# A change to a kernel

A Trainium2 kernel in raw Bass. Each change is traced through the code before it is run; then its result is given, and at the end why.

## The inputs

From the reference program:

~~~python
kernel_name = 'mk_conv_seq_d2_conv_nhwc768_r4_295d19'
~~~

The reference program's inputs, by name, type and shape:

~~~text
x: float32 [1, 48, 48, 192]
L0_conv_qkv_w: float32 [192, 576]
L0_conv_qkv_b: float32 [576]
L0_conv_proj_w: float32 [192, 192]
L0_conv_proj_b: float32 [192]
L0_conv_rel_pos_h: float32 [95, 16]
L0_conv_rel_pos_w: float32 [95, 16]
L0_conv_ln1_g: float32 [192]
L0_conv_ln1_b: float32 [192]
L0_conv_ln2_g: float32 [192]
L0_conv_ln2_b: float32 [192]
L0_conv_mlp_w1: float32 [192, 768]
L0_conv_mlp_b1: float32 [768]
L0_conv_mlp_w2: float32 [768, 192]
L0_conv_mlp_b2: float32 [192]
L1_conv_g1: float32 [192]
L1_conv_be1: float32 [192]
L1_conv_g2: float32 [192]
L1_conv_be2: float32 [192]
L1_conv_w1: float32 [8, 24, 24, 2]
L1_conv_b1: float32 [8, 24, 2]
L1_conv_w2: float32 [8, 24, 24, 2]
L1_conv_b2: float32 [8, 24, 2]
L1_conv_fc1_w: float32 [192, 768]
L1_conv_fc1_b: float32 [768]
L1_conv_fc2_w: float32 [768, 192]
L1_conv_fc2_b: float32 [192]
~~~

## The kernel

This version passes the check below. Parts that the changes do not touch are left out, as marked.

~~~python
from contextlib import ExitStack
import concourse.bass as bass
from concourse import mybir
F32 = mybir.dt.float32
F16 = mybir.dt.float16
ALU = mybir.AluOpType
ACT = mybir.ActivationFunctionType
AX = mybir.AxisListType.X
ds = bass.ds
S = 48
N = S * S
C = 192
C2 = C // 2
NH = 12
HD = C // NH
SCALE = HD ** -0.5
T = 96
NT = N // T
CT = 4
NC = NT // CT
CW = CT * T
# ... lines 22 to 30 left out
GT = KT // NQ
GU = GT * MP
LEAD = 15
H3 = 3
OR = 6
OT = S // OR
KF = S // 2 + 1
NB = 8
BS = C // NB
R3 = S // 3
NV = 9
QR = 3 * HD + 4 * R3
# ... lines 43 to 48 stand in the diff
    for c in range(NC):
        body(c, c + 1 < NC)
def wait_used(eng, sem, count):
    if not (isinstance(count, int) and count <= 0):
        eng.wait_ge(sem, count)
def norm_chunk(dve, nc, src, stats, mv, rstd, dst, sem, n, dst_free, beside_root=lambda: None):
    dve.nop(nofuse=True)
    for t in range(CT):
        ins = nc.vector.bn_stats(stats[:, t, :], src[:, t, :])
    ins.then_inc(sem["stats"], 1)
    dve.wait_ge(sem["stats"], n + 1)
    dve.nop(nofuse=True)
    for t in range(CT):
        ins = nc.vector.bn_aggr(mv[:, t, :], stats[:, t, :])
    ins.then_inc(sem["mean"], 1)
    dve.wait_ge(sem["mean"], n + 1)
    nc.vector.tensor_scalar(rstd[:, 0, :], mv[:, :, 1], EPS, None, ALU.add).then_inc(sem["var"], 1)
    beside_root()
    dve.wait_ge(sem["rstd"], n + 1)
    dst_free()
    for t in range(CT):
        ins = nc.vector.tensor_scalar(dst[:, t, :], src[:, t, :], mv[:, t, 0:1], rstd[:, 1, t:t + 1],
                                      ALU.subtract, ALU.mult)
    ins.then_inc(sem["out"], 1)
def norm_root(pool, nc, rstd, sem, n):
    pool.wait_ge(sem["var"], n + 1)
    nc.gpsimd.tensor_tensor(rstd[:, 1, :], rstd[:, 0, :], rstd[:, 2, :], ALU.pow).then_inc(sem["rstd"], 1)
def build(nc, d, out):
    ctx = ExitStack()
    with ctx:
        def sb(name, shape, dt=F32, where=ctx):
            return where.enter_context(nc.sbuf_tensor(name, shape, dt))
        def sem(name):
            return ctx.enter_context(nc.semaphore(name))
        def norm_sems(name):
            return {k: sem(f"{name}_{k}") for k in ("stats", "mean", "var", "rstd", "out")}
# ... lines 85 to 88 left out
        u1_d = nc.dram_tensor("u1_d", (S, 2, KF, C), F32).ap()
# ... lines 90 to 96 left out
        attn = sb("attn", [T, NT, C])
        v_all = sb("v_all", [128, NH, KT, HD])
        w_qkv = sb("w_qkv", [C2 + 1, 2, 3 * C])
        w_proj = sb("w_proj", [C2 + 1, 2, C])
        w_up = [sb("w_up0", [C2, 2, 2, HID], F16)]
        w_dn = [sb("w_dn0", [128, 2, HM, C], F16)]
        b_up = [sb(f"b_up{i}", [128, HM]) for i in range(2)]
        gain = [sb(f"gain{i}", [C2, 2]) for i in range(3)]
        shift = [sb(f"shift{i}", [C2, 2]) for i in range(3)]
        rows = sb("rows", [128, 4, C])
        ident = sb("ident", [128, 128])
        mask = sb("mask", [2 * S, 3])
        sel = sb("sel", [128, 2, HD + 1])
# ... lines 110 to 119 stand in the diff
        xh2 = [sb(f"xh{i}", [T, CT, C]) for i in range(2)]
        stats = sb("stats", [T, CT, 6])
        mv = sb("mv", [T, CT, 2])
        rstd = sb("rstd", [T, 3, CT])
        khlw = sb("khlw", [C2, 2, 2, 2, CW], F16)
        mx_p = sb("mx_p", [128, KT, MP])
        mx = sb("mx", [128, KT])
        mneg = sb("mneg", [GT, 128], F16)
        rden = sb("rden", [T, 2 * CT])
        half_of = sb("half_of", [2 * S, 2])
        with ExitStack() as r:
# ... lines 131 to 134 left out
            xin2 = [xin, sb("xin1", [T, CT, C], F32, r)]
        with ExitStack() as r:
            stage = [[sb(f"stage_{part}{i}", [2 * S, H3, N], F16, r) for part in ("hi", "lo")] for i in range(2)]
        with ExitStack() as r:
            x1 = sb("x1", [T, NT, C], F32, r)
            xnt_all = sb("xnt_all", [C2, NC, 2, 2, CW], F16, r)
            r3 = sb("r3", [T, NT, C], F32, r)
# ... lines 142 to 145 left out
        spare = sb("spare", [128, 2 * N], F16)
        with ExitStack() as r:
            stage.append([sb(f"stage_{part}2", [2 * S, H3, N], F16, r) for part in ("hi", "lo")])
        with ExitStack() as r:
            q96 = [sb(f"q96_{k}", [2 * S, 2, H3, N], F16, r) for k in ("h", "w")]
            stat = [sb(f"stat{i}", [2 * S, S, 2 * S], F16, r) for i in range(2)]
        with ExitStack() as r:
            v_ext = sb("v_ext", [128, 2, KT, 32], F32, r)
            prob = sb("prob", [128, 4, QW], F32, r)
            o_sb = sb("o_sb", [128, 2, CW], F32, r)
            w_up_f = [sb(f"w_up_f{i}", [C2, 2, HID], F32, r) for i in range(2)]
# ... lines 157 to 168 stand in the diff
        u_sb = sb("u_sb", [4 * KF, CT, C])
        w_up.append(sb("w_up1", [C2, 2, 2, HID], F16))
# ... lines 171 to 177 stand in the diff
        consts = sem("consts")
        sel_in = sem("sel_in")
        fw_zero = sem("fw_zero")
        fw_neg = sem("fw_neg")
        w_mlp_in = sem("w_mlp_in")
        w_scaled = sem("w_scaled")
        w_hi = sem("w_hi")
        w_pair = sem("w_pair")
        x_hi = sem("x_hi")
        x_lo = sem("x_lo")
        exponent = sem("exponent")
# ... lines 189 to 243 left out
        up0 = {k: sem(f"mlp0_{k}") for k in ("up_ps", "act", "hi", "lo", "dn_ps", "sum")}
        up1 = {k: sem(f"mlp1_{k}") for k in ("up_ps", "act", "hi", "lo", "dn_ps", "sum")}
        ln3 = norm_sems("ln3")
        h1_mul = sem("h1_mul")
        h1_ok = sem("h1_ok")
        r3_ok = sem("r3_ok")
        fw_ps = sem("fw_ps")
        u_ok = sem("u_ok")
        u_out = sem("u_out")
        f_in_ok = [sem("f_in0"), sem("f_in1")]
        fh_ps = sem("fh_ps")
# ... lines 255 to 261 stand in the diff
        fo_ok = sem("fo_ok")
        fi_ps = sem("fi_ps")
        fu_ok = sem("fu_ok")
        fu_out = sem("fu_out")
        u2_in = sem("u2_in")
        iw_ps = sem("iw_ps")
        x3_ok = sem("x3_ok")
        x3b_ok = sem("x3b_ok")
        x3_out = sem("x3_out")
        x3t_in = [sem("x3t_in0"), sem("x3t_in1")]
        ln4 = norm_sems("ln4")
# ... lines 273 to 276 left out
        x_t = d["x"].rearrange("(t p) c -> p t c", p=T)
        NCONST = [0]
        FIRST = 16 * 5
        def load(eng, dst, src):
            eng.dma_start(dst, src, allow_slow_non_contiguous=True).then_inc(consts, 16)
            NCONST[0] += 16
        def load_weights(eng):
            load(eng, w_proj[C2:C2 + 1, 1, :], d["L0_conv_proj_b"].rearrange("(o c) -> o c", o=1))
            load(eng, w_proj[0:C2, :, :], d["L0_conv_proj_w"].rearrange("(k p) n -> p k n", p=C2))
            for i, bu in enumerate(("L0_conv_mlp_b1", "L1_conv_fc1_b")):
                load(eng, b_up[i][:, :], d[bu].rearrange("(m p) -> p m", p=128))
            load(eng, gain[1][:, :], d["L0_conv_ln2_g"].rearrange("(k p) -> p k", p=C2))
            load(eng, shift[1][:, :], d["L0_conv_ln2_b"].rearrange("(k p) -> p k", p=C2))
            load(eng, gain[2][:, :], d["L1_conv_g2"].rearrange("(k p) -> p k", p=C2))
            load(eng, shift[2][:, :], d["L1_conv_be2"].rearrange("(k p) -> p k", p=C2))
            for i, nm in enumerate(("L0_conv_mlp_b2", "L1_conv_g1", "L1_conv_be1", "L1_conv_fc2_b")):
                load(eng, rows[:, i, :], d[nm].rearrange("(o c) -> o c", o=1).to_broadcast([128, C]))
        def load_transforms(eng):
# ... lines 295 to 312 stand in the diff
        def units(first, last):
            at = {x: [] for x in range(2 * STEPS)}
            for x in range(2 * STEPS):
                k = x // 6 * 5 + x % 6 + LEAD
                if x % 6 < 5:
                    if not (last and k // GU >= NQ - 1):
                        at[x].append(("max", k // GU + 1, k % GU))
                elif k % GU == GROUP_K and not (last and k // GU >= NQ):
                    at[x].append(("mt", k // GU, 0))
            for q in range(NQ):
                if not (first and q == 0):
                    at[2 * q * GS + 11].append(("out", q - 1, 0))
            return at
        def chunk_of(x, c):
            return x[:, ds(c, 1), :, :, :].rearrange("p o k l t -> p (o k) l t")
# ... lines 328 to 333 left out
        before = [("max", 0, k) for k in range(GU)] + [("max", 1, k) for k in range(LEAD)]
# ... lines 335 to 367 left out
        def _(sp):
            def load_x(c):
                wait_used(sp, ln1["out"], c - 1)
                sp.dma_start(xin2[c % 2][:, :, :], x_t[:, c * CT:(c + 1) * CT, :]).then_inc(x_in[c % 2], 16)
            def load_q96(k, c2):
                cols = slice(2 * c2 * CW, 2 * (c2 + 1) * CW)
                for r, part in enumerate((0, 1, 0)):
                    src = (kq_d[1, part], qw_d[part])[k][:, cols].rearrange("(x m) t -> m x t", m=2 * HD)
                    dst = q96[k][2 * HD * r:2 * HD * (r + 1), :, :, cols].rearrange("p g i t -> p (g i) t")
# ... lines 377 to 387 left out
            def load_table(i):
                table = (d["c_rel_h"], d["c_rel_w"])[i]
                sp.dma_start(rel[i][:, :, :].rearrange("p x y -> p (x y)"),
                             table[0:HD].rearrange("c x y -> c (x y)").unsqueeze(0)
                             .to_broadcast([6, HD, S * S])).then_inc(rel_in[i], 16)
# ... lines 393 to 400 left out
            sp.dma_start(mask[:, :], d["c_mask"][0:2 * HD, :].unsqueeze(0).to_broadcast([3, 2 * HD, 3]))\
# ... lines 402 to 423 left out
            def load_c(n, p, step=None):
                parts = [(qc[p][0:HD, :], kq_d[1, 0:1, ds(n * HD, HD), :]),
                         (kc[p][0:HD, :], kq_d[0, 0:1, ds(n * HD, HD), :])]
                for ab in range(2):
                    parts.append((qc[p][HD + ab * S:HD + (ab + 1) * S, :], rel_d[ab, ds(n, 1), :, 0, :]))
# ... lines 429 to 432 left out
            def load_k(n, p, step=None):
                for r, part in enumerate((0, 0, 1)):
                    if step is not None:
                        sp.wait_ge(s_ps, step + r)
                    sp.dma_start(ka[r * HD:(r + 1) * HD, p, :],
                                 kq_d[0, part:part + 1, ds(n * HD, HD), :].rearrange("o p t -> (o p) t"))\
                      .then_inc(k_in[p], 16)
            def load_qv(n, q, b, step=None):
                def rows(ab, i):
                    return rel_d[ab, ds(n, 1), i * R3:(i + 1) * R3, :, q * QW:(q + 1) * QW]\
                        .rearrange("o r h t -> (r h) o t").to_broadcast([2 * R3, 3, QW])
                v3 = qv[:, b, :, :].rearrange("p (i j) t -> p i j t", j=3)
                parts = [(qv[r * HD:(r + 1) * HD, b, :, :],
                          kq_d[1, part:part + 1, ds(n * HD, HD), q * QW:(q + 1) * QW]
                          .rearrange("o p t -> p o t").to_broadcast([HD, NV, QW]))
# ... lines 448 to 457 left out
            def m_through_dram(n, p, q, count):
# ... lines 459 to 462 left out
                sp.dma_start(qv[QR:QR + 1, b, :, :],
                             m_d[b:b + 1, :].unsqueeze(1).to_broadcast([1, NV, QW])).then_inc(qv_in[b], 16)
# ... lines 465 to 486 left out
            def store_rel(s, cols=slice(0, N), i0=0, i1=H3, done=None):
                first_head = 2 * H3 * (s // 2)
                heads = rel_d[s % 2, first_head + 2 * i0:first_head + 2 * i1]
                for hl in range(2):
                    sp.dma_start(heads[:, :, hl, cols].rearrange("(i e) r t -> (e r) i t", e=2),
                                 stage[(0, 2, 1, 1)[s]][hl][:, i0:i1, cols]).then_inc(done or q_out[s // 2], 16)
# ... lines 493 to 503 left out
            store_rel(0, slice(0, N // 2))
            sp.wait_ge(op_lo, op_done(2, 3))
            store_rel(2, slice(0, N // 2))
            sp.wait_ge(op_lo, op_done(0, OT - 1))
            store_rel(0, slice(N // 2, N))
            sp.wait_ge(op_lo, op_done(2, OT - 1))
            store_rel(2, slice(N // 2, N))
# ... lines 511 to 542 left out
            def load_xr(c):
                wait_used(sp, x1_ok, c)
                sp.dma_start(xin[:, :, :], x_t[:, ds(c * CT, CT), :]).then_inc(xr_in, 16)
            u1_t = u1_d.rearrange("(t a) r k c -> (a r k) t c", a=2)
            u2_t = u2_d.rearrange("(t a) r k c -> (a r k) t c", a=2)
            def store_u1(c):
                sp.wait_ge(u_ok, c + 1)
                sp.dma_start(u1_t[:, ds(c * CT, CT), :], u_sb[:, :, :]).then_inc(u_out, 16)
            def block0(c, more):
                if more:
                    load_xr(c + 1)
                if not is_at(c, 0):
                    store_u1(c - 1)
            load_xr(0)
            chunks(block0)
            store_u1(NC - 1)
# ... lines 559 to 566 stand in the diff
                    sp.dma_start(u2_d[:, r, ds(g * KG, KG), :],
                                 f_u[r * S:(r + 1) * S, :, :]).then_inc(fu_out, 16)
            f_load(0)
            f_load(1)
            for g in range(G):
                if g + 2 < G:
                    sp.wait_ge(fh_ps, g + 1)
                    f_load(g + 2)
                f_store(g)
            sp.wait_ge(fu_out, 32 * G)
            def load_u2(c):
                wait_used(sp, iw_ps, c)
                sp.dma_start(u_sb[:, :, :], u2_t[:, ds(c * CT, CT), :]).then_inc(u2_in, 16)
# ... lines 580 to 583 left out
            def to_wide_tiles(c):
                rows_c = x3_d[c * CW:(c + 1) * CW, :]
                sp.wait_ge(x3_ok, c + 1)
                sp.dma_start(rows_c.rearrange("(t p) c -> p t c", p=T), x1[:, ds(c * CT, CT), :]).then_inc(x3_out, 16)
# ... lines 588 to 603 left out
        def _(pool):
            nc.gpsimd.memset(rstd[:, 2, :], -0.5).then_inc(exponent, 1)
            pool.wait_ge(exponent, 1)
            for i in range(2):
                nc.gpsimd.memset(xnk[i][C2:C2 + 1, :, :], 1.0)
                ins = nc.gpsimd.memset(xnt[i][C2:C2 + 1, :, :], 1.0)
            ins.then_inc(ones_row, 1)
            pool.wait_ge(ones_row, 1)
            nc.gpsimd.memset(f_w[:, :, :, :, :], 0.0).then_inc(fw_zero, 1)
            def columns_first(c):
                wait_used(pool, kqw_out[c % 2], 32 * (c // 2))
                for i in range(2):
                    pool.wait_ge(kq_lo, 4 * c + 3 + i)
                    nc.gpsimd.tensor_copy(khlw[:, c % 2, i, :, :].rearrange("p l (w h) -> p l w h", w=S),
                                          khl[:, c % 2, 2 + i, :, :].rearrange("p l (h w) -> p l w h", w=S))\
# ... lines 619 to 624 stand in the diff
            pool.wait_ge(halves, 1)
            nc.gpsimd.tensor_copy(half_of[:, 1:2], mask[:, 0:1])
            nc.gpsimd.tensor_scalar(half_of[:, 0:1], mask[:, 0:1], -1.0, 1.0, ALU.mult, ALU.add).then_inc(halves, 1)
            for c in range(NC):
                if c + 2 < NC:
                    norm_root(pool, nc, rstd, ln1, c + 2)
                columns_first(c)
            pool.wait_ge(op_ps, 4 * OT)
            pool.wait_ge(q_first, 32)
            pool.wait_ge(q_rest, 32)
            nc.gpsimd.memset(v_ext[:, :, :, HD:HD + 1], 1.0)
# ... lines 636 to 640 left out
            def copy_v(n, p):
                nc.gpsimd.tensor_copy(v_ext[:, p, :, 0:HD],
                                      v_all[:, ds(n, 1), :, :].rearrange("p o j c -> p (o j) c")).then_inc(v_in, 1)
# ... lines 644 to 646 left out
            for w in w_up_f + w_dn_f:
                nc.gpsimd.tensor_scalar(w[:, :, :], w[:, :, :], WS, None, ALU.mult).then_inc(w_scaled, 1)
# ... lines 649 to 667 left out
            def bias_into(c, row, norm, done):
                pool.wait_ge(norm["out"], c + 1)
                x1_c = x1[:, ds(c * CT, CT), :]
                nc.gpsimd.tensor_tensor(x1_c, x1_c, rows[0:T, row:row + 1, :].to_broadcast([T, CT, C]),
                                        ALU.add).then_inc(done, 1)
            def block0(c, more):
                lo_of_hidden(c, up0, range(POOL_TILES))
                if more:
                    norm_root(pool, nc, rstd, ln2, c + 1)
                    bias_into(c + 1, 0, ln2, x1b_ok)
                if not is_at(c, 0):
                    skip(c - 1)
                norm_root(pool, nc, rstd, ln3, c)
            def skip(c):
                pool.wait_ge(h1_ok, c + 1)
                nc.gpsimd.tensor_tensor(r3[:, ds(c * CT, CT), :], h1[:, :, :], y_sb[:, :, :],
                                        ALU.add).then_inc(r3_ok, 1)
# ... lines 685 to 691 stand in the diff
                nc.gpsimd.tensor_tensor(x, x, rows[:, 3:4, :].to_broadcast([128, 3, C]), ALU.add).then_inc(x3b_ok, 1)
            def block1(c, more):
                if more:
                    norm_root(pool, nc, rstd, ln4, c + 1)
                pool.wait_ge(up1["lo"], (c + 1) * HM)
                bias_into_wide(c)
            norm_root(pool, nc, rstd, ln4, 0)
            chunks(block1)
# ... lines 700 to 706 stand in the diff
                                 scale=SCALE).then_inc(wk_ok, 1)
            def in_key_order(x):
                return x.rearrange("p (j a b) -> p a j b", j=3, b=R3)
            def gain_bias(c):
                act.wait_ge(t1_ps, c + 1)
                wait_used(act, v_ps, c - 1)
                for k in range(2):
                    nc.scalar.activation(xnt[c % 2][0:C2, k, :], ps[0:C2, k, 0:CW], ACT.Identity,
                                         bias=shift[0][:, k:k + 1], scale=gain[0][:, k:k + 1])
                    nc.scalar.activation(in_key_order(xnk[c % 2][0:C2, k, :]),
                                         ps[0:C2, k, 0:CW].rearrange("p (a j b) -> p a j b", j=3, b=R3),
                                         ACT.Identity, bias=shift[0][:, k:k + 1],
                                         scale=gain[0][:, k:k + 1]).then_inc(xnt_ok, 1)
            gain_bias(0)
            def table_hi(i):
                act.wait_ge(rel_in[i], 16)
                nc.scalar.activation(rel_hi[i][:, :, :], rel[i][:, :, :], ACT.Copy).then_inc(rel_h16, 1)
            def table(i, e):
                act.wait_ge(rel_pair, i + 1)
                act.wait_ge(halves, 2)
                nc.scalar.activation(stat[i][:, :, e * S:(e + 1) * S], rel_hi[i][:, :, :], ACT.Copy,
                                     scale=half_of[:, e:e + 1]).then_inc(stat_done, 1)
            for c in range(NC):
# ... lines 730 to 738 left out
                for i in range(4):
                    act.wait_ge(kq_ps, 4 * c + i + 1)
                    nc.scalar.activation(khl[:, c % 2, i, 0, :], ps[0:C2, 2 + i, 0:CW], ACT.Copy).then_inc(kq_hi, 1)
            act.wait_ge(stat_done, 4)
            for tile, (s, i) in enumerate(OP_ORDER):
# ... lines 744 to 747 left out
                nc.scalar.activation(out_hi[0], x, ACT.Copy).then_inc(op_hi, 1)
            act.wait_ge(q_first, 32)
            act.wait_ge(q_rest, 32)
            def attn_transposed(c, bank=4):
                act.wait_ge(at_ps, c + 1)
                wait_used(act, pr_ps, c)
                nc.scalar.activation(at_t[0:C2, :, :], ps[0:C2, bank:bank + 2, 0:CW], ACT.Copy).then_inc(att_ok, 1)
            def norm_transposed(c, i, ps_sem, done, bank=4):
                act.wait_ge(ps_sem, c + 1)
                wait_used(act, x_lo, c + i * NC)
                for k in range(2):
                    nc.scalar.activation(xnt_f[:, k, :], ps[0:C2, bank + k, 0:CW], ACT.Identity,
                                         bias=shift[1 + i][:, k:k + 1], scale=gain[1 + i][:, k:k + 1])\
                      .then_inc(done, 1)
                act.wait_ge(done, 2 * c + 2)
                nc.scalar.activation(chunk_of(xnt_all, c)[:, :, 0, :], xnt_f[:, :, :], ACT.Copy).then_inc(x_hi, 1)
# ... lines 764 to 780 left out
            def out_group(n, p, q):
                par = (NQ * p + q) % 2
                act.wait_ge(pv_ps, n * PAIRS + (q + 1) * (GS // 2))
                if q == 2:
                    act.wait_ge(unit_ps, units_to(n, "out", 0))
                elif q == 1 and not is_at(n, 0):
                    act.wait_ge(unit_ps, units_to(n, "out", -1))
                elif q == 0 and not is_at(n, 0):
                    act.wait_ge(unit_ps, units_to(n - 1, "out", 1))
                nc.scalar.activation(o_sb[:, par, :], ps[:, 7, 0:CW], ACT.Copy).then_inc(o_ok, 1)
            period(0, 0)
            period(1, 1)
            for i in range(1, NH // 2 - 1):
# ... lines 794 to 800 stand in the diff
            def gelus(c, i, sems, between):
                wait_used(act, sems["lo"], c * HM)
                def hi(m):
                    act.wait_ge(sems["act"], c * HM + m + 1)
                    nc.scalar.activation(hid[:, m, 0, :], hid_f[:, m, :], ACT.Copy).then_inc(sems["hi"], 1)
                for m in range(HM):
                    if m == 2:
                        between()
                    act.wait_ge(sems["up_ps"], c * HM + m + 1)
                    nc.scalar.activation(hid_f[:, m, :], ps[:, m % 2, 0:CW], ACT.Gelu,
                                         bias=b_up[i][:, m:m + 1], scale=1 / WS).then_inc(sems["act"], 1)
# ... lines 812 to 816 left out
            def spectrum(c):
                act.wait_ge(fw_ps, c + 1)
                wait_used(act, u_out, 16 * c)
                nc.scalar.activation(u_sb[:, :, :].rearrange("p (a b) c -> p a (b c)", a=2),
                                     ps[0:4 * KF, 6:8, 0:2 * C], ACT.Copy).then_inc(u_ok, 1)
            def block0(c, more):
                gelus(c, 0, up0, lambda: attn_transposed(c + 1) if more else None)
                if more:
                    norm_transposed(c + 1, 0, t2_ps, xn2_ok)
                if c > 0:
                    spectrum(c - 1)
            chunks(block0)
            spectrum(NC - 1)
# ... lines 830 to 858 stand in the diff
                if more:
                    norm_transposed(c + 1, 1, t4_ps, xn4_ok)
            norm_transposed(0, 1, t4_ps, xn4_ok)
            chunks(block1)
        @block.tensor
        def _(pe):
            def mm(o, l, r, start=True, stop=True):
                return nc.tensor.matmul(o, l, r, start=start, stop=stop)
            def mm_quarters(bank, w, l, r):
                for c in range(0, 128, 32):
                    ins = nc.tensor.matmul(ps[c:c + 32, bank, 0:w], l[:, c:c + 32], r, start=True, stop=True,
                                           tile_position=(0, c))
                return ins
            def stay_awake(count, bank, x):
                for _ in range(count):
                    mm(ps[:, bank, 0:CW], x[:, 0:128], x[:, 0:CW])
            def transposes(src, bank):
                for k in range(2):
                    for t in range(CT):
                        ins = nc.tensor.transpose(ps[0:C2, bank + k, t * T:(t + 1) * T],
                                                  src[:, t, k * C2:(k + 1) * C2], ident[0:T, 0:T])
# ... lines 880 to 888 left out
            for c in range(NC):
# ... lines 890 to 892 left out
                for i in range(4):
                    wait_used(pe, kq_lo, 4 * (c - 1) + i + 1)
                    col = (C if i < 2 else 0) + (i % 2) * C2
                    xn = (xnk if i < 2 else xnt)[c % 2]
                    mm(ps[0:C2, 2 + i, 0:CW], w_qkv[0:C2, 0, col:col + C2], xn[0:C2, 0, :], stop=False)
                    mm(ps[0:C2, 2 + i, 0:CW], w_qkv[:, 1, col:col + C2], xn[:, 1, :],
# ... lines 899 to 901 left out
                for j in range(3):
                    o = ps[:, 6 + j // 2, (j % 2) * C:(j % 2 + 1) * C]
                    mm(o, xk[0:C2, 0, j * 128:(j + 1) * 128], w_qkv[0:C2, 0, 2 * C:3 * C], stop=False)
                    ins = mm(o, xk[:, 1, j * 128:(j + 1) * 128], w_qkv[:, 1, 2 * C:3 * C], start=False)
# ... lines 906 to 909 left out
            def op_tile(s, i):
# ... lines 911 to 913 left out
                for j in range(OR):
# ... lines 915 to 921 left out
                    ins = mm(o, stat[s % 2][:, r, :], x)
# ... lines 923 to 931 left out
            def ring_unit(n, p, unit, count, slot):
# ... lines 933 to 947 left out
                elif kind == "mt":
                    pe.wait_ge(mx_red, n * NQ + group + 1)
                    nc.tensor.matmul(ps[0:GT, slot, 0:128], mx[:, q * GT:(q + 1) * GT], ident[:, :],
                                     start=True, stop=True, tile_position=(0, 0)).then_inc(unit_ps, 1)
                else:
                    pe.wait_ge(o_ok, n * NQ + group + 1)
                    for t in range(CT):
                        for c in range(0, T, 32):
                            ins = nc.tensor.matmul(ps[c:c + 32, slot, t * 2 * (HD + 1):(t + 1) * 2 * (HD + 1)],
                                                   o_sb[:, (NQ * p + group) % 2, t * T + c:t * T + c + 32],
                                                   sel[:, :, :].rearrange("p h c -> p (h c)"), start=True,
                                                   stop=True, tile_position=(0, c))
                    ins.then_inc(unit_ps, 1)
            def attn_transposed(c, bank=4):
# ... lines 962 to 964 left out
                transposes(attn[:, c * CT:(c + 1) * CT, :], bank).then_inc(at_ps, 1)
            def project(c, bank=6):
                pe.wait_ge(att_ok, c + 1)
                for t in range(CT):
                    for k in range(2):
                        ins = mm(ps[0:T, bank + t // 2, (t % 2) * C:(t % 2 + 1) * C],
                                 at_t[0:C2 + k, k, t * T:(t + 1) * T], w_proj[0:C2 + k, k, :],
# ... lines 972 to 993 left out
            def values(n, p, s):
# ... lines 995 to 998 left out
                for e in range(2):
                    for j in range(2):
                        r = 32 * (2 * e + j)
                        ins = nc.tensor.matmul(ps[r:r + 32, 7, 0:CW], v_ext[:, p, (s + e) % GS, :],
                                               prob[:, s4(p, s + e), j * CW:(j + 1) * CW],
                                               start=(s % GS == 0), stop=(s % GS == GS - 2),
                                               tile_position=(0, r))
# ... lines 1006 to 1049 left out
            def up(c, i, sems, before_tile):
                x = chunk_of(xnt_all, c)
                def hi_products(m):
                    wait_used(pe, sems["act"], c * HM + m - 1 if m > 1 or not is_at(c, 0) else 0)
                    for k in range(2):
                        for part in range(2):
                            mm(ps[:, m % 2, 0:CW], w_up[i][:, k, part, m * 128:(m + 1) * 128], x[:, k, 0, :],
                               start=(k == 0 and part == 0), stop=False)
                def lo_products(m):
                    for k in range(2):
                        ins = mm(ps[:, m % 2, 0:CW], w_up[i][:, k, 0, m * 128:(m + 1) * 128], x[:, k, 1, :],
# ... lines 1061 to 1073 left out
            def down(c, i, sems, half_way):
                W, late = (T, (1, 3)) if i == 0 else (128, (1,))
                def hi_products(t, tiles):
                    for m in tiles:
                        for part in range(2):
                            mm(down_tile(t), hid[:, m, 0, t * W:(t + 1) * W], w_dn[i][:, part, m, :],
                               start=(m == 0 and part == 0), stop=False)
                def lo_products(t):
                    for m in range(HM):
                        ins = mm(down_tile(t), hid[:, m, 1, t * W:(t + 1) * W], w_dn[i][:, 0, m, :],
# ... lines 1084 to 1103 left out
            def dft(c):
                pe.wait_ge(h1_ok, c + 1)
                for j in range(2):
                    ins = mm(ps[0:4 * KF, 6 + j, 0:2 * C], dft_w[:, :],
# ... lines 1108 to 1120 left out
                    if more:
                        pe.wait_ge(x1_ok, c + 2)
                    else:
                        pe.wait_ge(u_ok, c - 1)
                    dft(c - 1)
            pe.wait_ge(w_pair, 4)
            chunks(block0)
            pe.wait_ge(u_ok, NC - 1)
            stay_awake(34, 4, hid[:, 0, 0, :])
            dft(NC - 1)
            stay_awake(44, 4, hid[:, 0, 0, :])
# ... lines 1132 to 1179 stand in the diff
            stay_awake(42, 3, hid[:, 0, 0, :])
            def inverse_w(c):
                pe.wait_ge(u2_in, 16 * (c + 1))
                wait_used(pe, x3_ok, c)
                for j in range(2):
                    ins = mm(ps[0:T, 6 + j, 0:2 * C], idft_w[:, :],
                             u_sb[:, 2 * j:2 * j + 2, :].rearrange("p t c -> p (t c)"))
                ins.then_inc(iw_ps, 1)
            def block1(c, more):
                if more:
                    inverse_w(c + 1)
                up(c, 1, up1, {})
                down(c, 1, up1, lambda: norm_transposed(c + 1, ln4, t4_ps) if more else None)
            pe.wait_ge(fu_ok, G)
# ... lines 1194 to 1199 left out
        def _(dve):
            def norm1(c):
                dve.wait_ge(x_in[c % 2], 16 * (c // 2 + 1))
                norm_chunk(dve, nc, xin2[c % 2], stats, mv, rstd, xh2[c % 2], ln1, c,
# ... lines 1204 to 1206 left out
            def table_parts(i):
                dve.wait_ge(rel_h16, i + 1)
                dve.wait_ge(halves, 1)
                nc.vector.scalar_tensor_tensor(out=rel_hi[i][:, :, :], in0=rel_hi[i][:, :, :],
                                               scalar=mask[:, 2:3], in1=rel[i][:, :, :],
                                               op0=ALU.mult, op1=ALU.add).then_inc(rel_pair, 1)
            for c in range(NC):
# ... lines 1214 to 1222 left out
                for j in range(3):
                    nc.vector.tensor_copy(v_all[:, :, ds(c * 3 + j, 1), :].rearrange("p n o c -> p n (o c)"),
# ... lines 1225 to 1240 left out
            def projected(c, bank=6, beside_root=lambda: None):
                dve.wait_ge(pr_ps, c + 1)
                dve.wait_ge(xr_in, 16 * (c + 1))
                x1_c = x1[:, ds(c * CT, CT), :]
                nc.vector.tensor_tensor(x1_c.rearrange("p (a b) c -> p a (b c)", a=2), ps[0:T, bank:bank + 2, 0:2 * C],
                                        xin[:, :, :].rearrange("p (a b) c -> p a (b c)", a=2),
                                        ALU.add).then_inc(x1_ok, 1)
                dve.wait_ge(x1_ok, c + 1)
                norm_chunk(dve, nc, x1_c, stats, mv, rstd, xh2[0], ln2, c,
                           lambda: wait_used(dve, t2_ps, c), beside_root)
            def ring_unit(n, p, unit, count, slot):
# ... lines 1252 to 1263 left out
                elif kind == "mt":
                    if not (is_at(n, 0) and group == 0):
                        dve.wait_ge(m_out, 16 * (n * NQ + group))
                    nc.vector.tensor_scalar(mneg[:, :], ps[0:GT, slot, 0:128], -1.0, None,
                                            ALU.mult).then_inc(unit_ok, 1)
                else:
                    o = ps[0:T, slot, 0:2 * CT * (HD + 1)].rearrange("p (t h c) -> p h t c", h=2, c=HD + 1)
# ... lines 1271 to 1275 left out
                    a = attn[:, 2 * CT * q:2 * CT * (q + 1), ds(head * HD, HD)]
                    nc.vector.tensor_tensor(a.rearrange("p (h t) c -> p h t c", h=2), o[:, :, :, 0:HD],
                                            r.unsqueeze(3).to_broadcast([T, 2, CT, HD]),
                                            ALU.mult).then_inc(unit_ok, 1)
# ... lines 1280 to 1296 left out
            def mlp_sum(c, sems, res_ok, free):
# ... lines 1298 to 1300 left out
                nc.vector.scalar_tensor_tensor(out=y_sb[:, :, :].rearrange("p (a b) c -> p a (b c)", a=2),
                                               in0=ps[0:T, 2:4, 0:2 * C], scalar=1 / WS,
                                               in1=x1[:, ds(c * CT, CT), :].rearrange("p (a b) c -> p a (b c)", a=2),
                                               op0=ALU.mult, op1=ALU.add).then_inc(sems["sum"], 1)
# ... lines 1305 to 1309 left out
            def block0(c, more):
# ... lines 1311 to 1314 left out
                else:
                    lo_of_hidden(c, up0, tiles)
                mlp_sum(c, up0, x1b_ok, lambda: wait_used(dve, r3_ok, c))
                dve.wait_ge(up0["sum"], c + 1)
                norm_chunk(dve, nc, y_sb, stats, mv, rstd, xh2[1], ln3, c, lambda: None)
                dve.wait_ge(ln3["out"], c + 1)
                wait_used(dve, fw_ps, c)
                wait_used(dve, r3_ok, c)
                nc.vector.tensor_tensor(h1[:, :, :], xh2[1][:, :, :],
                                        rows[0:T, 1:2, :].to_broadcast([T, CT, C]), ALU.mult).then_inc(h1_mul, 1)
                dve.wait_ge(h1_mul, c + 1)
                nc.vector.tensor_tensor(h1[:, :, :], h1[:, :, :],
# ... lines 1327 to 1341 stand in the diff
                wait_used(dve, fi_ps, g)
                nc.vector.tensor_tensor(f_o[:, :, :], f_y[:, :, :], f_c[:, :, :], ALU.subtract).then_inc(fo_ok, 1)
            dve.wait_ge(r3_ok, NC)
            def inverse(c, beside_root):
                dve.wait_ge(iw_ps, c + 1)
                x3_c = x1[:, ds(c * CT, CT), :]
                nc.vector.tensor_tensor(x3_c.rearrange("p (a b) c -> p a (b c)", a=2), ps[0:T, 6:8, 0:2 * C],
                                        r3[:, ds(c * CT, CT), :].rearrange("p (a b) c -> p a (b c)", a=2),
                                        ALU.add).then_inc(x3_ok, 1)
                dve.wait_ge(x3_ok, c + 1)
                norm_chunk(dve, nc, x3_c, stats, mv, rstd, xh2[0], ln4, c,
                           lambda: wait_used(dve, t4_ps, c), beside_root)
            def block1(c, more):
# ... lines 1355 to 1366 left out
                nc.vector.scalar_tensor_tensor(out=y[:, 0:2 * C], in0=ps[:, 2, 0:2 * C], scalar=1 / WS,
                                               in1=x3[:, 0:2 * C], op0=ALU.mult, op1=ALU.add)
                nc.vector.scalar_tensor_tensor(out=y[:, 2 * C:3 * C], in0=ps[:, 3, 0:C], scalar=1 / WS,
                                               in1=x3[:, 2 * C:3 * C], op0=ALU.mult, op1=ALU.add)\
# ... lines 1371 to 1374 left out
        assert NCONST[0] == ALL_CONSTS, (NCONST[0], ALL_CONSTS)
# ... lines 1376 to 1379 left out
def constants():
# ... lines 1381 to 1394 left out
    row, col = rh % R3 == x, rw % R3 == x
    c["c_onehot"] = np.concatenate([row, row, col, col, np.ones((1, N))]).astype(np.float16)
# ... lines 1397 to 1412 left out
    for a in range(2):
        dw[a, :, a, 0], dw[a, :, a, 1] = np.cos(ang), -np.sin(ang)
        iw[a, 0, :, a], iw[a, 1, :, a] = wt * np.cos(ang).T / S, -wt * np.sin(ang).T / S
    c["c_dft_w"] = (dw / S).reshape(T, 4 * KF).astype(np.float32)
    c["c_idft_w"] = iw.reshape(4 * KF, T).astype(np.float32)
# ... lines 1418 to 1421 left out
    c["c_dft_h"] = np.stack([fwd, inv], 1).astype(np.float32)
    return c
def kernel(**inputs):
# ... lines 1425 to 1436 left out
    arrays["f_w"] = np.ascontiguousarray(np.stack([np.ascontiguousarray(inputs[n]).transpose(3, 0, 1, 2)
                                                   for n in ("L1_conv_w1", "L1_conv_w2")]))
    for short, name in (("f_b1", "L1_conv_b1"), ("f_b2", "L1_conv_b2")):
# ... lines 1440 to 1447 left out
~~~

## The check

Each version is built for the chip and then run in the instruction-level simulator with its race detector on. The run must end, and the outputs must be finite and agree with the reference within bounds. A version can fail by a data race, a semaphore race, a deadlock, NaN or inf, wrong values, a read of memory that it has not written, or a refusal by the build. The simulator fills memory that was never written with NaN and refuses most reads of bytes that still belong to an earlier tile.

## Change 1, to the kernel above

~~~diff
--- before.py
+++ after.py
@@ -43,6 +43,12 @@
 LAM = 0.01
 KG = 5
 G = KF // KG
+FC = 2 * BS
+FG = C // FC
+FR = 64
+FP = FR + FC
+FN = FG // 2 * KG * S
+FPAD = FR - FC
 EPS = 1e-5
 WS = 256.0
 def chunks(body):
@@ -110,10 +116,11 @@
         dft_w = sb("dft_w", [T, 4 * KF])
         idft_w = sb("idft_w", [4 * KF, T])
         dft_h = sb("dft_h", [2 * S, 2, 2 * S])
-        f_w = sb("f_w", [C2, 2, 2, 2, C2])
-        f_wn = sb("f_wn", [C2, 2, C2])
-        f_b1 = sb("f_b1", [C2, 2, 2])
-        f_b2 = sb("f_b2", [2 * S, C])
+        dft_hi = sb("dft_hi", [FP, 2 * S])
+        f_w = sb("f_w", [FP, 2, FG, 2, FR])
+        f_b1 = sb("f_b1", [FP, FG])
+        f_b2 = sb("f_b2", [FP, FG, KG, FC])
+        table_in = sb("table_in", [T, CT])
         with ExitStack() as r:
             qc0, kc0 = (sb(n, [128, N], F16, r) for n in ("qc0", "kc0"))
         xin = sb("xin", [T, CT, C])
@@ -157,12 +164,11 @@
             w_dn_f = [sb(f"w_dn_f{i}", [128, HM, C], F32, r) for i in range(2)]
         with ExitStack() as r:
             hid_f = sb("hid_f", [128, HM, CW], F32, r)
-        f_x = sb("f_x", [C2, 2, KG, 2, S])
-        f_a = sb("f_a", [C2, 2, KG, 2, S])
-        f_r = sb("f_r", [C2, 2, KG, 2, S])
-        f_y = sb("f_y", [2 * S, KG, C])
-        f_c = sb("f_c", [2 * S, KG, C])
-        f_o = sb("f_o", [2 * S, KG, C])
+        f_x = sb("f_x", [FP, 2, FN])
+        f_a = sb("f_a", [FP, 2 * FN + FPAD])
+        f_y = sb("f_y", [FP, 2, FN])
+        f_c = sb("f_c", [FP, 2, FN])
+        f_o = sb("f_o", [FP, 2, FN])
         f_u = sb("f_u", [2 * S, KG, C])
         h1 = sb("h1", [T, CT, C])
         hid = sb("hid", [128, HM, 2, CW], F16)
@@ -171,7 +177,7 @@
         w_dn.append(sb("w_dn1", [128, 2, HM, C], F16))
         xnt_f = sb("xnt_f", [C2, 2, CW])
         y_sb = sb("y_sb", [T, CT, C])
-        f_in = sb("f_in", [2 * S, 2, KG, C])
+        f_in = sb("f_in", [2 * S, 2, KG * C + FPAD])
         at_t = sb("at_t", [C2 + 1, 2, CW])
         ps = ctx.enter_context(nc.psum_tensor("ps", [128, 8, 512], F32))
         first_in = sem("first_in")
@@ -255,7 +261,7 @@
         fx_ok = sem("fx_ok")
         f1_ps = sem("f1_ps")
         fa_ok = sem("fa_ok")
-        fr_ok = sem("fr_ok")
+        f_pads = sem("f_pads")
         f2_ps = sem("f2_ps")
         fy_ok = sem("fy_ok")
         fc_ok = sem("fc_ok")
@@ -295,18 +301,24 @@
             load(eng, dft_w[:, :], d["c_dft_w"])
             load(eng, idft_w[:, :], d["c_idft_w"])
             load(eng, dft_h[:, :, :], d["c_dft_h"])
-            load(eng, f_b1[:, :, :].rearrange("p r k -> p (r k)"), d["f_b1"].rearrange("r (k p) -> p (r k)", p=C2))
+            eng.wait_ge(fw_zero, 4)
             for r in range(2):
-                load(eng, f_b2[r * S:(r + 1) * S, :], d["f_b2"][r:r + 1, :].to_broadcast([S, C]))
+                load(eng, dft_hi[r * FR:r * FR + S, :], d["c_dft_h"][r * S:(r + 1) * S, 1, :])
+                load(eng, f_b1[r * FR:r * FR + FC, :], d["f_b1"][r:r + 1, :].rearrange("o (g p) -> p (o g)", p=FC))
+                for g in range(FG):
+                    load(eng, f_b2[r * FR:r * FR + S, g, :, :],
+                         d["f_b2"][r:r + 1, g * FC:(g + 1) * FC].unsqueeze(1).to_broadcast([S, KG, FC]))
         def load_filters(eng, layer):
-            eng.wait_ge(fw_zero, 1)
+            eng.wait_ge(fw_zero, 4)
             for b in range(NB):
-                p0 = (b % 4) * BS
-                load(eng, f_w[p0:p0 + BS, layer, b // 4, :, p0:p0 + BS],
+                p0 = (b % 2) * BS
+                load(eng, f_w[p0:p0 + BS, layer, b // 2, :, p0:p0 + BS],
                      d["f_w"][layer, :, b].rearrange("r k o -> k r o"))
+                for r in range(2):
+                    load(eng, f_w[FR + p0:FR + p0 + BS, layer, b // 2, r, p0:p0 + BS], d["f_w"][layer, 1 - r, b])
         def wait_consts(eng):
             eng.wait_ge(consts, ALL_CONSTS)
-        ALL_CONSTS = 16 * (2 + 4 + 2 + 4 + 3 + 1 + 2 + 2 * NB)
+        ALL_CONSTS = 16 * (2 + 4 + 2 + 4 + 3 + 2 * (2 + FG) + 2 * 3 * NB)
         assert GU * 6 == 2 * GS * 5
         GROUP_K = LEAD % 5 + 5
         ROW_STORES = 16 * 4
@@ -559,8 +571,9 @@
             sp.wait_ge(u_out, 16 * NC)
             def f_load(g):
                 for r in range(2):
-                    sp.dma_start(f_in[r * S:(r + 1) * S, g % 2, :, :],
-                                 u1_d[:, r, ds(g * KG, KG), :]).then_inc(f_in_ok[g % 2], 16)
+                    sp.dma_start(f_in[r * S:(r + 1) * S, g % 2, 0:KG * C],
+                                 u1_d[:, r, ds(g * KG, KG), :].rearrange("h f c -> h (f c)"))\
+                      .then_inc(f_in_ok[g % 2], 16)
             def f_store(g):
                 sp.wait_ge(fu_ok, g + 1)
                 for r in range(2):
@@ -619,6 +632,10 @@
                       .then_inc(qw_ok, 1)
             norm_root(pool, nc, rstd, ln1, 0)
             norm_root(pool, nc, rstd, ln1, 1)
+            nc.gpsimd.memset(dft_hi[:, :], 0.0).then_inc(fw_zero, 1)
+            nc.gpsimd.memset(f_b1[:, :], 0.0).then_inc(fw_zero, 1)
+            nc.gpsimd.memset(f_b2[:, :, :, :], 0.0).then_inc(fw_zero, 1)
+            pool.wait_ge(fw_zero, 4)
             pool.wait_ge(mask_in, 16)
             pool.wait_ge(ln1["rstd"], 2)
             nc.gpsimd.memset(mask[4 * HD:6 * HD, 2:3], -1.0).then_inc(halves, 1)
@@ -685,7 +702,10 @@
             norm_root(pool, nc, rstd, ln2, 0)
             bias_into(0, 0, ln2, x1b_ok)
             chunks(block0)
+            for b in range(2):
+                nc.gpsimd.memset(f_in[:, b, KG * C:KG * C + FPAD], 0.0)
             skip(NC - 1)
+            nc.gpsimd.memset(f_a[:, 2 * FN:2 * FN + FPAD], 0.0).then_inc(f_pads, 1)
             def bias_into_wide(c):
                 pool.wait_ge(x3t_in[c % 2], 16 * (c // 2 + 1))
                 x = x3t[:, c % 2, :, :]
@@ -700,7 +720,7 @@
         @block.scalar
         def _(act):
             act.wait_ge(exponent, 1)
-            nc.scalar.activation(f_wn[:, 0, 0:CT], rstd[:, 2, :], ACT.Copy)
+            nc.scalar.activation(table_in[:, :], rstd[:, 2, :], ACT.Copy)
             act.wait_ge(first_in, FIRST)
             nc.scalar.activation(w_qkv[0:C2, :, C:2 * C], w_qkv[0:C2, :, C:2 * C], ACT.Copy, scale=SCALE)
             nc.scalar.activation(w_qkv[C2:C2 + 1, 1, C:2 * C], w_qkv[C2:C2 + 1, 1, C:2 * C], ACT.Copy,
@@ -794,7 +814,10 @@
                 period(2 * i, 0)
                 period(2 * i + 1, 1)
             wait_consts(act)
-            nc.scalar.activation(f_wn[:, :, :], f_w[:, 0, :, 1, :], ACT.Copy, scale=-1.0).then_inc(fw_neg, 1)
+            for layer in range(2):
+                ins = nc.scalar.activation(f_w[FR:FP, layer, :, 0, 0:FC], f_w[FR:FP, layer, :, 0, 0:FC], ACT.Copy,
+                                           scale=-1.0)
+            ins.then_inc(fw_neg, 1)
             period(NH - 2, 0)
             period(NH - 1, 1)
             out_group(NH - 1, 1, NQ - 1)
@@ -830,29 +853,29 @@
             def f_transformed(g):
                 act.wait_ge(fh_ps, g + 1)
                 wait_used(act, f1_ps, g)
-                nc.scalar.activation(f_x[:, :, :, :, :].rearrange("p a k r h -> p a (k r h)"),
-                                     ps[0:C2, 0:2, 0:KG * 2 * S], ACT.Copy).then_inc(fx_ok, 1)
+                nc.scalar.activation(f_x[:, :, :], ps[0:FP, 0:2, 0:FN], ACT.Copy).then_inc(fx_ok, 1)
             def f_inverse(g):
                 act.wait_ge(fi_ps, g + 1)
                 wait_used(act, fu_out, 32 * g)
-                nc.scalar.activation(f_u[:, 0:4, :].rearrange("p (a b) c -> p a (b c)", a=2),
-                                     ps[0:2 * S, 4:6, 0:2 * C], ACT.Copy)
-                nc.scalar.activation(f_u[:, 4, :], ps[0:2 * S, 6, 0:C], ACT.Copy).then_inc(fu_ok, 1)
+                for a in range(2):
+                    ins = nc.scalar.activation(
+                        f_u[:, :, a * 2 * FC:(a + 1) * 2 * FC].rearrange("p f (g c) -> p g f c", g=2),
+                        ps[0:2 * S, 6 + a, 0:FN].rearrange("p (g f c) -> p g f c", g=2, f=KG), ACT.Copy)
+                ins.then_inc(fu_ok, 1)
             f_transformed(0)
             for g in range(G):
                 act.wait_ge(f1_ps, g + 1)
                 wait_used(act, f2_ps, g)
-                for k in range(2):
-                    for r in range(2):
-                        ins = nc.scalar.activation(
-                            f_a[:, k, :, r, :],
-                            ps[0:C2, 2 + k, r * KG * S:(r + 1) * KG * S].rearrange("p (k h) -> p k h", h=S),
-                            ACT.Relu, bias=f_b1[:, r, k:k + 1])
+                for j in range(FG):
+                    w = KG * S
+                    ins = nc.scalar.activation(f_a[:, j * w:(j + 1) * w],
+                                               ps[0:FP, 2 + j // 2, j % 2 * w:(j % 2 + 1) * w],
+                                               ACT.Relu, bias=f_b1[:, j:j + 1])
                 ins.then_inc(fa_ok, 1)
+                if g + 1 < G:
+                    f_transformed(g + 1)
                 if g > 0:
                     f_inverse(g - 1)
-                if g + 1 < G:
-                    f_transformed(g + 1)
             f_inverse(G - 1)
             def block1(c, more):
                 gelus(c, 1, up1, lambda: None)
@@ -1132,48 +1155,52 @@
             def transform(g):
                 pe.wait_ge(f_in_ok[g % 2], 32 * (g // 2 + 1))
                 wait_used(pe, fx_ok, g)
-                for k in range(2):
+                for j in range(FG):
                     for f in range(KG):
-                        ins = mm(ps[0:C2, k, f * 2 * S:(f + 1) * 2 * S], f_in[:, g % 2, f, k * C2:(k + 1) * C2],
-                                 dft_h[:, 0, :])
+                        x = f_in[:, g % 2, f * C + j * FC:f * C + j * FC + FR]
+                        col = j % 2 * KG * S + f * S
+                        for r in range(2):
+                            ins = nc.tensor.matmul(ps[r * FR:(r + 1) * FR, j // 2, col:col + S], x,
+                                                   dft_h[:, 0, r * S:(r + 1) * S], start=True, stop=True,
+                                                   tile_position=(0, r * FR))
                 ins.then_inc(fh_ps, 1)
             def layer1(g):
                 pe.wait_ge(fx_ok, g + 1)
                 wait_used(pe, fa_ok, g)
-                for k in range(2):
-                    for r in range(2):
-                        o = ps[0:C2, 2 + k, r * KG * S:(r + 1) * KG * S].rearrange("p (k h) -> p k h", h=S)
-                        w_r, w_i = f_w[:, 0, k, 0, :], f_w[:, 0, k, 1, :]
-                        mm(o, w_r, f_x[:, k, :, r, :], stop=False)
-                        ins = mm(o, f_wn[:, k, :] if r == 0 else w_i, f_x[:, k, :, 1 - r, :], start=False)
+                for j in range(FG):
+                    cols = slice(j % 2 * KG * S, (j % 2 + 1) * KG * S)
+                    ins = mm(ps[0:FP, 2 + j // 2, cols],
+                             f_w[:, 0, j, :, :].rearrange("p r c -> p (r c)")[:, 0:FP], f_x[:, j // 2, cols])
                 ins.then_inc(f1_ps, 1)
             def layer2(g):
-                pe.wait_ge(fr_ok, g + 1)
-                wait_used(pe, fu_ok, g)
-                for f in range(KG):
-                    for k in range(2):
-                        o = ps[0:2 * S, 4 + f // 2, (f % 2) * C + k * C2:(f % 2) * C + (k + 1) * C2]
-                        mm(o, f_a[:, k, f, :, :].rearrange("p r h -> p (r h)"), f_w[:, 1, k, 0, :], stop=False)
-                        ins = mm(o, f_r[:, k, f, :, :].rearrange("p r h -> p (r h)"), f_w[:, 1, k, 1, :],
-                                 start=False)
+                pe.wait_ge(fa_ok, g + 1)
+                wait_used(pe, fy_ok, g)
+                for j in range(FG):
+                    for f in range(KG):
+                        col = j % 2 * KG * FC + f * FC
+                        x = f_a[:, j * KG * S + f * S:j * KG * S + f * S + FR]
+                        for r in range(2):
+                            ins = nc.tensor.matmul(ps[r * FR:(r + 1) * FR, 4 + j // 2, col:col + FC], x,
+                                                   f_w[:, 1, j, r, 0:FC], start=True, stop=True,
+                                                   tile_position=(0, r * FR))
                 ins.then_inc(f2_ps, 1)
             def inverse(g):
                 pe.wait_ge(fo_ok, g + 1)
-                for j in range(-(-KG // 2)):
-                    w = min(2, KG - 2 * j)
-                    ins = mm(ps[0:2 * S, 4 + j, 0:w * C], dft_h[:, 1, :],
-                             f_o[:, 2 * j:2 * j + w, :].rearrange("p f c -> p (f c)"))
+                wait_used(pe, fu_ok, g)
+                for a in range(2):
+                    ins = mm(ps[0:2 * S, 6 + a, 0:FN], dft_hi[:, :], f_o[:, a, :])
                 ins.then_inc(fi_ps, 1)
             pe.wait_ge(fw_neg, 1)
             pe.wait_ge(up0["sum"], NC)
             pe.wait_ge(u_ok, NC)
+            pe.wait_ge(f_pads, 1)
             transform(0)
             for g in range(G):
                 layer1(g)
+                if g + 1 < G:
+                    transform(g + 1)
                 if g > 0:
                     inverse(g - 1)
-                if g + 1 < G:
-                    transform(g + 1)
                 layer2(g)
             stay_awake(14, 3, hid[:, 0, 0, :])
             inverse(G - 1)
@@ -1327,15 +1354,10 @@
                                         rows[0:T, 2:3, :].to_broadcast([T, CT, C]), ALU.add).then_inc(h1_ok, 1)
             chunks(block0)
             for g in range(G):
-                dve.wait_ge(fa_ok, g + 1)
-                wait_used(dve, f2_ps, g)
-                nc.vector.tensor_scalar(f_r[:, :, :, 0, :], f_a[:, :, :, 1, :], -1.0, None, ALU.mult)
-                nc.vector.tensor_copy(f_r[:, :, :, 1, :], f_a[:, :, :, 0, :]).then_inc(fr_ok, 1)
                 dve.wait_ge(f2_ps, g + 1)
-                nc.vector.tensor_tensor(f_y[:, 0:4, :].rearrange("p (a b) c -> p a b c", a=2),
-                                        ps[0:2 * S, 4:6, 0:2 * C].rearrange("p a (b c) -> p a b c", b=2),
-                                        f_b2[:, :].unsqueeze(1).unsqueeze(1).to_broadcast([2 * S, 2, 2, C]), ALU.add)
-                nc.vector.tensor_tensor(f_y[:, 4, :], ps[0:2 * S, 6, 0:C], f_b2[:, :], ALU.add).then_inc(fy_ok, 1)
+                nc.vector.tensor_tensor(f_y[:, :, :], ps[0:FP, 4:6, 0:FN],
+                                        f_b2[:, :, :, :].rearrange("p (a g) f c -> p a (g f c)", a=2),
+                                        ALU.add).then_inc(fy_ok, 1)
                 dve.wait_ge(fy_ok, g + 1)
                 nc.vector.tensor_scalar(f_c[:, :, :], f_y[:, :, :], -LAM, LAM, ALU.max, ALU.min).then_inc(fc_ok, 1)
                 dve.wait_ge(fc_ok, g + 1)
~~~

### Trace

**Step 1, the hunks.**
- Constants: FC=48, FG=4, FR=64, FP=112, FN=480, FPAD=16.
- Tensors before the overlays: adds dft_hi and table_in; changes f_w, f_b1, f_b2; removes f_wn.
- Tensors after the overlays: f_x, f_a, f_y, f_c, f_o reshaped, f_r removed, f_in padded.
- Semaphores: fr_ok becomes f_pads.
- Loads: dft_hi, f_b1, f_b2, f_w in halves at partitions 0 and 64; ALL_CONSTS.
- SP: f_load into 960 of 976 columns.
- Pool: three memsets on fw_zero; pads of f_in and f_a.
- ACT: warm-up output, negation in f_w, copies from banks 0-1 and 6-7, relu from 2-3, order of f_transformed and f_inverse.
- PE: transform, layer1, layer2, inverse on banks 0-1, 2-3, 4-5, 6-7.
- DVE: f_r removed; one bias add.

**Step 2, counts.** Does consts add up? Transforms add, per r, one dft_hi, one f_b1 and four f_b2 loads: 2*(2+FG)=12. Filters give 8*(1+2)=24 per layer, 48 for two, equal to `2 * 3 * NB`. It agrees. fw_zero receives f_w's memset and three more, so 4, and every wait is on the full 4. The calling lines of load_transforms are left out, so its engine is not known.

**Step 3, values.** Is the filter block right? Rows 0-47 hold (wr, wi). Rows 64-111 hold d[1-r], so (wi, wr), and ACT negates r=0: (-wi, wr). Out real = xr*wr - xi*wi, out imaginary = xr*wi + xi*wr. `(r c)[0:112]` puts real in columns 0-47, zero in 48-63, imaginary in 64-111. Partitions 48-63 of f_x come from 64-wide slices of f_in, finite, and meet zero rows of f_w. For f=4, j=3 the slice is 912:976, exactly the padded width. In layer2 the last slice of f_a is 912:976, also within 976. Rows 48-63 of f_y are finite and meet zero rows of dft_hi. The arithmetic holds.

**Step 4, the PSUM pipeline.** g=0: transform(0), layer1(0), transform(1) needs fx_ok 1, layer2(0) needs fa_ok 1. ACT: f_transformed(0), relu on f1_ps 1, f_transformed(1) on fh_ps 2. g=1: layer1(1), transform(2), inverse(0) on fo_ok 1, layer2(1) on fa_ok 2 and fy_ok 1. ACT's f_inverse(0) follows fi_ps 1. g=4: no transform, inverse(3) on fo_ok 4 and fu_ok 3, layer2(4) on fa_ok 5. No cycle. Banks are guarded: 0-1 by fx_ok, 2-3 by fa_ok, 4-5 by fy_ok, 6-7 by fu_ok, and `stay_awake(14, 3, ...)` follows fa_ok 5. Both matmuls of a pair have row position 0 and differ in column only, so the Trainium skill's PSUM page rule about different row tiles is not touched. Bias add has one PSUM input, as that page requires.

**Step 5, pads.** f_a's pad falls in hid_f's bytes; is it early? The memset follows `skip(NC - 1)`, which waits h1_ok NC, after up0's last sum. PE waits `f_pads` 1, and Pool's f_in pads precede that memset. Pool's eight cores each serve their own partitions and each finishes its own share in order, so the last increment covers the earlier memsets.

**Step 6, the overlay layout.** Buffers opened in `with ExitStack() as r` are released, and the next allocation begins at the same base. From `v_ext` on the printed list is complete, so offsets from that base can be formed. KT=18, QW=768 (prob holds two CW parts). HID is in lines left out; the name's 768, four times C, gives HM=6.
- v_ext 2*18*32*4 = 4608, ends 4608.
- prob 4*768*4 = 12288, ends 16896.
- o_sb 3072, ends 19968.
- w_up_f two of 6144: 19968-26112, 26112-32256.
- w_dn_f two of 4608: 32256-36864, 36864-41472.

Before the change, the second list: f_x, f_a, f_r, f_y, f_c, f_o, f_u at 3840 each end at 26880; h1 29952; hid (9216) 39168; u_sb (3072) 42240; w_up1 42240-48384. So w_up1 began 768 bytes above the end of w_dn_f1.

After: f_x 3840, f_a 7744, f_y 11584, f_c 15424, f_o 19264, f_u 23104, h1 26176, hid 35392, u_sb 38464, w_up1 38464-44608, w_dn1 44608-49216. Removing f_r, less the 64 bytes that f_a grew, pulled everything from f_y to f_in down by 3776 bytes.

Now w_up1 covers 38464-41472 of w_dn_f1, on partitions 0-95.

**Step 7, are the two live together?** w_up_f and w_dn_f are staging for all four MLP weights: Pool runs `for w in w_up_f + w_dn_f:` scaling each in place with w_scaled, so w_dn_f1 is scaled last. The f16 pairs w_up[1] and w_dn[1] are made from them, and PE does `pe.wait_ge(w_pair, 4)` before block0, so all four pairs are made in the attention phase. Could w_up1 be written only after w_dn_f1's last read? The converting lines are left out. The Pool order is up0, up1, dn0, dn1; a conversion in that order writes w_up1 before w_dn_f1 is read, and it waits only for the second w_scaled, so it would run unordered against Pool's in-place scaling of w_dn_f1. Only a conversion taking dn1 before up1 would escape, and nothing printed suggests one. The passing layout had no need of such an order.

**Step 8, the other moved buffers.** xnt_f, y_sb, f_in and at_t begin at 49216 or above, past 41472. hid and u_sb overlap the staging, but their uses come with block0, after w_pair 4. Total growth is about 3,740 before the base and 3648 less at the end of at_t, still under the q96/stat overlay of 73728; that overlay now ends about 3,740 bytes higher, and the absolute total cannot be formed. The risk there is modest.

**Step 9, operand rules.** Start partitions are 0 and 64; the matmul outputs at 64 match `tile_position=(0, r * FR)`. ACT's negation starts at 64. Widths of 480 fp32 fit a bank. These close.

**Step 10, weighing.** Dataflow, counts and PSUM order hold. The fault is the layout: w_up1 slid onto w_dn_f1 while both are in use before block0. The first thing expected is the race detector reporting the write of w_up1 against the accesses of w_dn_f1; wrong MLP weights would follow. The forecast depends on HID=768 and on the unseen conversion order, which leaves some room for a pass.

Verdict before the run: it fails with a data race (chance of passing: 30 in 100).

### Result

The version failed with a data race.

~~~text
RaceCondition: Single-core race (core 0)
READ(w_dn_f1) without proper synchronization with prior op WRITE(w_up1) which is Pool instruction #47, but this READ is only synchronized with Pool instructions through #44.
Prior Instruction I-1392 :  PL TensorCopy out=[dt.float16@w_up1_set:[[3072, 96], [1536, 2], [1, 768]]] in=[dt.float32@w_up_f1_set:[[1536, 96], [1, 1536]]]  update:S[w_hi]++1
Current Instruction I-1393 :  PL TensorCopy out=[dt.float16@w_dn1_set:[[2304, 128], [1, 1152]]] in=[dt.float32@w_dn_f1_set:[[1152, 128], [1, 1152]]]  update:S[w_hi]++1
~~~

## Trying a fix

Steps 6 and 7 found this: Pool's write of `w_up1` (#47) meets its read of `w_dn_f1`, synchronized only through #44. The message's widths 1536 and 1152 confirm HID=768 and HM=6. `w_up1` needs 3008 more bytes below it; `y_sb` supplies 3072 and is first written after `w_pair`.

~~~diff
--- before.py
+++ after.py
@@ -174,8 +174,8 @@
         hid = sb("hid", [128, HM, 2, CW], F16)
         u_sb = sb("u_sb", [4 * KF, CT, C])
+        y_sb = sb("y_sb", [T, CT, C])
         w_up.append(sb("w_up1", [C2, 2, 2, HID], F16))
         w_dn.append(sb("w_dn1", [128, 2, HM, C], F16))
         xnt_f = sb("xnt_f", [C2, 2, CW])
-        y_sb = sb("y_sb", [T, CT, C])
         f_in = sb("f_in", [2 * S, 2, KG * C + FPAD])
         at_t = sb("at_t", [C2 + 1, 2, CW])
~~~

`y_sb` takes 38464-41536, so `w_up1` starts 64 bytes above the end of `w_dn_f1`, 41472. `mlp_sum` follows `down`, which follows PE's wait for `w_pair` 4, so `y_sb` is ordered after the staging. `f_in` and later tensors keep their addresses and the space total stays. A left-out early use of `y_sb`, or a later race that this failure hid, remains possible; a pass is likelier. Chance of passing: 84 in 100.

The patched version passed the check.

The run confirms the new layout: the copy of `w_up1` no longer meets `w_dn_f1`, and the rest of the change passed the check with it (not run on a chip). The patch cures the fault, adds no wait and gives up no part of the change. That `mlp_sum` waits for `down` before it writes `y_sb` was guessed, since the lines that open `mlp_sum` are left out.

## Why change 1 failed

Buffers opened `with ExitStack() as r` give their bytes back, so later buffers may be written only after the last read of the staging beneath them. In the passing kernel `w_up1` began at 42240, above the staging's end, and that spacing alone protected these lines.

A chip would be harmed (not run): even with a wait between the copies, the overwritten weights are gone, so a wait would silence only the race report. The rule comes from the allocation code and the message.

The trace in hindsight. Step 6 decided it: 41472 against 38464, with 42240 before, all recounted correctly. Step 7 reached the right buffers but guessed at left-out lines. Its "it would run unordered against Pool's in-place scaling of w_dn_f1" names another partner than the reported one, the copy's read in I-1393. The message reports nothing against I-1392, which wrote `w_up1` before that read, so the run does not bear out an unordered scaling or the guess that the copy "waits only for the second w_scaled". Its order up0, up1, dn0, dn1 is right for the printed scaling loop but is not what the conversion ran, since the `w_up1` copy comes directly before the `w_dn1` copy. The result settles that these two copies sit on Pool and that up1 precedes dn1. The patched version keeps the counts, pads and PSUM order closed in steps 2 to 5, and the space left open in step 8 sufficed. No second fault was named.

To carry over. When a change deletes or resizes a buffer allocated over released staging, recompute the offset of every later buffer in the list and compare those written early with the staging's end; a buffer that nobody edited may slide onto data still to be read.
